# Edge ranking loop on the Vector engine: two windows per trip with a second pair of scratch buffers

A Trainium2 kernel in raw Bass, reviewed for correctness before it was run.

## The reference

~~~python
import numpy as np
import jax
import jax.numpy as jnp
def _softmax(x, axis=-1):
    return jax.nn.softmax(x, axis=axis)
def _gelu(x):
    return jax.nn.gelu(x, approximate=True)
def _silu(x):
    return jax.nn.silu(x)
def _sigmoid(x):
    return jax.nn.sigmoid(x)
def _layernorm(x, axis=-1, eps=1e-05):
    m = jnp.mean(x, axis=axis, keepdims=True)
    v = jnp.var(x, axis=axis, keepdims=True)
    return (x - m) / jnp.sqrt(v + eps)
def _scatter_add(tgt, idx, src, axis=0):
    return tgt.at[idx].add(src)
def _segment_sum(src, seg, n):
    return jax.ops.segment_sum(src, seg, n)
kernel_name = 'mk_gnn_resnorm_d4_gnn_r8_bb705a'
def setup_inputs(seed: int=0):
    np.random.seed(seed)
    _w = jnp.asarray
    def _rec_inputs():
        import jax
        import jax.numpy as jnp
        _gk = jax.random.key(seed)
        x = -0.0003713 + 1 * jax.random.normal(jax.random.fold_in(_gk, 1), (6250, 128), jnp.float32)
        _s = jax.random.randint(jax.random.fold_in(_gk, 2), (100000,), 0, 6250, jnp.int32)
        _d = jax.random.randint(jax.random.fold_in(_gk, 3), (100000,), 0, 6250, jnp.int32)
        _loop = jnp.arange(6250, dtype=jnp.int32)
        src = jnp.concatenate([_s, _d, _loop])
        dst = jnp.concatenate([_d, _s, _loop])
        _o = jnp.argsort(dst, stable=True)
        src = src[_o]
        dst = dst[_o]
        edge_attr_64 = 0.000189758 + 1.00013 * jax.random.normal(jax.random.fold_in(_gk, 12), (206250, 64), jnp.float32)
        edge_type_8 = jax.random.randint(jax.random.fold_in(_gk, 14), (206250,), 0, 8, jnp.int32)
        edge_weight = jax.random.uniform(jax.random.fold_in(_gk, 15), (206250,), jnp.float32, 0.0, 1)
        return (x, src, dst, edge_attr_64, edge_type_8, edge_weight)
    x, src, dst, edge_attr_64, edge_type_8, edge_weight = _rec_inputs()
    def _L0_gnn_setup():
        import jax, jax.numpy as jnp
        import numpy as np
        N_NODES = 12500
        N_EDGES = 400000
        IN_FEATS = 128
        H_FEATS = 128
        NUM_HEADS = 4
        NEG_SLOPE = 0.2
        def gat_layer(h, src, dst, ew, W, al, ar, b, n_nodes):
            H, Dh = al.shape
            feat = (h @ W).reshape(n_nodes, H, Dh)
            el = jnp.sum(feat * al[None], axis=-1)
            er = jnp.sum(feat * ar[None], axis=-1)
            e = jax.nn.leaky_relu(el[src] + er[dst], NEG_SLOPE)
            m = jax.ops.segment_max(e, dst, num_segments=n_nodes)
            m = jnp.where(jnp.isfinite(m), m, 0.0)
            ex = jnp.exp(e - m[dst])
            s = jax.ops.segment_sum(ex, dst, num_segments=n_nodes)
            a = ex / jnp.maximum(s[dst], 1e-20)
            a = a * ew[:, None]
            msg = a[:, :, None] * feat[src]
            out = jax.ops.segment_sum(msg, dst, num_segments=n_nodes)
            out = out + b.reshape(1, H, Dh)
            return jax.nn.elu(out).reshape(n_nodes, H * Dh)
        key = jax.random.key(seed)
        ks = jax.random.split(key, 12)
        d = {}
        d['in_feat'] = jax.random.normal(ks[0], (N_NODES, IN_FEATS), jnp.float32)
        d['edge_weights'] = jax.random.uniform(ks[1], (N_EDGES,), jnp.float32)
        d['src'] = jax.random.randint(ks[2], (N_EDGES,), 0, N_NODES, jnp.int32)
        d['dst'] = jax.random.randint(ks[3], (N_EDGES,), 0, N_NODES, jnp.int32)
        s = 1.0 / np.sqrt(IN_FEATS)
        d['W0'] = jax.random.normal(ks[4], (IN_FEATS, H_FEATS), jnp.float32) * s
        d['attn_l0'] = jax.random.normal(ks[5], (NUM_HEADS, H_FEATS // NUM_HEADS), jnp.float32) * s
        d['attn_r0'] = jax.random.normal(ks[6], (NUM_HEADS, H_FEATS // NUM_HEADS), jnp.float32) * s
        d['bias0'] = jnp.zeros((H_FEATS,), jnp.float32)
        d['W1'] = jax.random.normal(ks[7], (H_FEATS, H_FEATS), jnp.float32) * s
        d['attn_l1'] = jax.random.normal(ks[8], (NUM_HEADS, H_FEATS // NUM_HEADS), jnp.float32) * s
        d['attn_r1'] = jax.random.normal(ks[9], (NUM_HEADS, H_FEATS // NUM_HEADS), jnp.float32) * s
        d['bias1'] = jnp.zeros((H_FEATS,), jnp.float32)
        return d
    _L0_gnn_all = _L0_gnn_setup()
    _L0_gnn_in = {k: v for k, v in _L0_gnn_all.items() if k in ('W0', 'attn_l0', 'attn_r0', 'bias0', 'W1', 'attn_l1', 'attn_r1', 'bias1')}
    del _L0_gnn_all
    def _L1_gnn_setup():
        import jax, jax.numpy as jnp
        import numpy as np
        N = 12500
        NNZ = 200000
        F_IN = 128
        F_OUT = 128
        def _spmm(edge_val, edge_row, edge_col, x, n):
            gathered = edge_val[:, None] * x[edge_col]
            return jax.ops.segment_sum(gathered, edge_row, num_segments=n)
        key = jax.random.key(seed)
        ks = jax.random.split(key, 8)
        return {'features': jax.random.normal(ks[0], (N, F_IN), dtype=jnp.float32), 'edge_val': jax.random.uniform(ks[1], (NNZ,), dtype=jnp.float32), 'W1': jax.random.normal(ks[2], (F_IN, F_OUT), dtype=jnp.float32) * 0.05, 'b1': jax.random.normal(ks[3], (F_OUT,), dtype=jnp.float32) * 0.05, 'W2': jax.random.normal(ks[4], (F_IN, F_OUT), dtype=jnp.float32) * 0.05, 'b2': jax.random.normal(ks[5], (F_OUT,), dtype=jnp.float32) * 0.05, 'edge_row': jax.random.randint(ks[6], (NNZ,), 0, N, dtype=jnp.int32), 'edge_col': jax.random.randint(ks[7], (NNZ,), 0, N, dtype=jnp.int32)}
    _L1_gnn_all = _L1_gnn_setup()
    _L1_gnn_in = {k: v for k, v in _L1_gnn_all.items() if k in ('W1', 'b1', 'W2', 'b2')}
    del _L1_gnn_all
    def _L2_gnn_setup():
        import jax, jax.numpy as jnp
        import numpy as np
        N_NODES = 12500
        N_EDGES = 100000
        IN_CH = 128
        EDGE_CH = 64
        OUT_CH = 128
        EPS = 1e-12
        def l2_normalize(v, axis=-1):
            norm = jnp.sqrt(jnp.sum(v * v, axis=axis, keepdims=True))
            return v / jnp.maximum(norm, EPS)
        key = jax.random.key(seed)
        k1, k2, k3, k4, k5 = jax.random.split(key, 5)
        x = jax.random.normal(k1, (N_NODES, IN_CH), dtype=jnp.float32)
        edge_index = jax.random.randint(k2, (2, N_EDGES), 0, N_NODES, dtype=jnp.int64)
        edge_attr = jax.random.normal(k3, (N_EDGES, EDGE_CH), dtype=jnp.float32)
        fan_in = IN_CH + EDGE_CH
        bound = 1.0 / np.sqrt(fan_in)
        W = jax.random.uniform(k4, (OUT_CH, fan_in), minval=-bound, maxval=bound, dtype=jnp.float32)
        b = jax.random.uniform(k5, (OUT_CH,), minval=-bound, maxval=bound, dtype=jnp.float32)
        return {'x': x, 'edge_index': edge_index, 'edge_attr': edge_attr, 'W': W, 'b': b}
    _L2_gnn_all = _L2_gnn_setup()
    _L2_gnn_in = {k: v for k, v in _L2_gnn_all.items() if k in ('W', 'b')}
    del _L2_gnn_all
    def _L3_gnn_setup():
        import jax, jax.numpy as jnp
        import numpy as np
        N_NODES = 12500
        N_REL = 8
        EMB = 128
        N_EDGES = 200000
        key = jax.random.key(seed)
        k1, k2, k3, k4, k5 = jax.random.split(key, 5)
        node_emb = jax.random.normal(k1, (N_NODES, EMB), dtype=jnp.float32)
        weights = jax.random.normal(k2, (N_REL, EMB, EMB), dtype=jnp.float32) / np.sqrt(EMB)
        src = jax.random.randint(k3, (N_EDGES,), 0, N_NODES, dtype=jnp.int32)
        rel = jax.random.randint(k4, (N_EDGES,), 0, N_REL, dtype=jnp.int32)
        dst = jax.random.randint(k5, (N_EDGES,), 0, N_NODES, dtype=jnp.int32)
        return {'node_emb': node_emb, 'weights': weights, 'src': src, 'rel': rel, 'dst': dst}
    _L3_gnn_all = _L3_gnn_setup()
    _L3_gnn_in = {k: v for k, v in _L3_gnn_all.items() if k in ('weights',)}
    del _L3_gnn_all
    return {'x': x, 'src': src, 'dst': dst, 'edge_attr_64': edge_attr_64, 'edge_type_8': edge_type_8, 'edge_weight': edge_weight, 'L0_gnn_W0': _L0_gnn_in['W0'], 'L0_gnn_attn_l0': _L0_gnn_in['attn_l0'], 'L0_gnn_attn_r0': _L0_gnn_in['attn_r0'], 'L0_gnn_bias0': _L0_gnn_in['bias0'], 'L0_gnn_W1': _L0_gnn_in['W1'], 'L0_gnn_attn_l1': _L0_gnn_in['attn_l1'], 'L0_gnn_attn_r1': _L0_gnn_in['attn_r1'], 'L0_gnn_bias1': _L0_gnn_in['bias1'], 'L1_gnn_W1': _L1_gnn_in['W1'], 'L1_gnn_b1': _L1_gnn_in['b1'], 'L1_gnn_W2': _L1_gnn_in['W2'], 'L1_gnn_b2': _L1_gnn_in['b2'], 'L2_gnn_W': _L2_gnn_in['W'], 'L2_gnn_b': _L2_gnn_in['b'], 'L3_gnn_weights': _L3_gnn_in['weights']}
def reference(x, src, dst, edge_attr_64, edge_type_8, edge_weight, L0_gnn_W0, L0_gnn_attn_l0, L0_gnn_attn_r0, L0_gnn_bias0, L0_gnn_W1, L0_gnn_attn_l1, L0_gnn_attn_r1, L0_gnn_bias1, L1_gnn_W1, L1_gnn_b1, L1_gnn_W2, L1_gnn_b2, L2_gnn_W, L2_gnn_b, L3_gnn_weights):
    import jax
    import jax.numpy as jnp
    def _L0_gnn_ref(in_feat, edge_weights, src, dst, W0, attn_l0, attn_r0, bias0, W1, attn_l1, attn_r1, bias1):
        import jax, jax.numpy as jnp
        import numpy as np
        N_NODES = 12500
        N_EDGES = 400000
        IN_FEATS = 128
        H_FEATS = 128
        NUM_HEADS = 4
        NEG_SLOPE = 0.2
        def gat_layer(h, src, dst, ew, W, al, ar, b, n_nodes):
            H, Dh = al.shape
            feat = (h @ W).reshape(n_nodes, H, Dh)
            el = jnp.sum(feat * al[None], axis=-1)
            er = jnp.sum(feat * ar[None], axis=-1)
            e = jax.nn.leaky_relu(el[src] + er[dst], NEG_SLOPE)
            m = jax.ops.segment_max(e, dst, num_segments=n_nodes)
            m = jnp.where(jnp.isfinite(m), m, 0.0)
            ex = jnp.exp(e - m[dst])
            s = jax.ops.segment_sum(ex, dst, num_segments=n_nodes)
            a = ex / jnp.maximum(s[dst], 1e-20)
            a = a * ew[:, None]
            msg = a[:, :, None] * feat[src]
            out = jax.ops.segment_sum(msg, dst, num_segments=n_nodes)
            out = out + b.reshape(1, H, Dh)
            return jax.nn.elu(out).reshape(n_nodes, H * Dh)
        n = in_feat.shape[0]
        h = gat_layer(in_feat, src, dst, edge_weights, W0, attn_l0, attn_r0, bias0, n)
        h = gat_layer(h, src, dst, edge_weights, W1, attn_l1, attn_r1, bias1, n)
        return h
    def _L1_gnn_ref(features, edge_val, W1, b1, W2, b2, edge_row, edge_col):
        import jax, jax.numpy as jnp
        import numpy as np
        N = 12500
        NNZ = 200000
        F_IN = 128
        F_OUT = 128
        def _spmm(edge_val, edge_row, edge_col, x, n):
            gathered = edge_val[:, None] * x[edge_col]
            return jax.ops.segment_sum(gathered, edge_row, num_segments=n)
        n = features.shape[0]
        Lf = _spmm(edge_val, edge_row, edge_col, features, n)
        inter_feature = Lf * features
        inter_part1 = (Lf + features) @ W1 + b1
        Li = _spmm(edge_val, edge_row, edge_col, inter_feature, n)
        inter_part2 = Li @ W2 + b2
        return inter_part1 + inter_part2
    def _L2_gnn_ref(x, edge_index, edge_attr, W, b):
        import jax, jax.numpy as jnp
        import numpy as np
        N_NODES = 12500
        N_EDGES = 100000
        IN_CH = 128
        EDGE_CH = 64
        OUT_CH = 128
        EPS = 1e-12
        def l2_normalize(v, axis=-1):
            norm = jnp.sqrt(jnp.sum(v * v, axis=axis, keepdims=True))
            return v / jnp.maximum(norm, EPS)
        row, col = (edge_index[0], edge_index[1])
        n_nodes = x.shape[0]
        msg = jnp.concatenate([x[row], edge_attr], axis=1)
        msg = l2_normalize(msg, axis=1)
        sums = jax.ops.segment_sum(msg, col, num_segments=n_nodes)
        counts = jax.ops.segment_sum(jnp.ones((msg.shape[0],), dtype=msg.dtype), col, num_segments=n_nodes)
        agg = sums / jnp.maximum(counts, 1.0)[:, None]
        out = agg @ W.T + b
        return l2_normalize(out, axis=1)
    def _L3_gnn_ref(node_emb, weights, src, rel, dst):
        import jax, jax.numpy as jnp
        import numpy as np
        N_NODES = 12500
        N_REL = 8
        EMB = 128
        N_EDGES = 200000
        n, e = node_emb.shape
        r = weights.shape[0]
        fr = src + n * rel
        vals = jnp.ones(src.shape[0], dtype=node_emb.dtype)
        rowsum = jax.ops.segment_sum(vals, fr, num_segments=r * n)
        vals = vals / rowsum[fr]
        msgs = vals[:, None] * node_emb[dst]
        agg = jax.ops.segment_sum(msgs, fr, num_segments=r * n)
        agg = agg.reshape(r, n, e)
        out = jnp.einsum('rij,rnj->ni', weights, agg)
        return jax.nn.relu(out)
    edge_index = jnp.stack([src, dst])
    x = _layernorm(x + _L0_gnn_ref(x, edge_weight, src, dst, L0_gnn_W0, L0_gnn_attn_l0, L0_gnn_attn_r0, L0_gnn_bias0, L0_gnn_W1, L0_gnn_attn_l1, L0_gnn_attn_r1, L0_gnn_bias1), axis=-1)
    x = _layernorm(x + _L1_gnn_ref(x, edge_weight, L1_gnn_W1, L1_gnn_b1, L1_gnn_W2, L1_gnn_b2, src, dst), axis=-1)
    x = _layernorm(x + _L2_gnn_ref(x, edge_index, edge_attr_64, L2_gnn_W, L2_gnn_b), axis=-1)
    x = _layernorm(x + _L3_gnn_ref(x, L3_gnn_weights, src, edge_type_8, dst), axis=-1)
    return x
_drawn_inputs = setup_inputs
def setup_inputs(seed=0):
    import zlib
    import numpy as np
    out = dict(_drawn_inputs(seed))
    spreads = {'L0_gnn_bias0': (0.0, 0.1), 'L0_gnn_bias1': (0.0, 0.1)}
    factors = {'edge_attr_64': 30.833,
     'L0_gnn_attn_r0': 64.0,
     'L0_gnn_attn_l1': 27.918,
     'L0_gnn_attn_r1': 64.0,
     'L1_gnn_b1': 8.0,
     'L1_gnn_b2': 7.073,
     'L2_gnn_W': 3.0}
    for name, (base, spread) in spreads.items():
        noise = np.random.default_rng([zlib.crc32(name.encode()), seed]).standard_normal(out[name].shape)
        drawn = base * np.exp(spread * noise) if base else spread * noise
        out[name] = jnp.asarray(drawn.astype(out[name].dtype))
    for name, factor in factors.items():
        out[name] = (out[name] * factor).astype(out[name].dtype)
    return out
~~~

## The kernel before

This version passed the check below.

Parts that the change does not touch are left out, as marked.

~~~python
from contextlib import ExitStack
import concourse.bass as bass
from concourse import mybir
F32 = mybir.dt.float32
BF16 = mybir.dt.bfloat16
I32 = mybir.dt.int32
ALU = mybir.AluOpType
ACT = mybir.ActivationFunctionType
AX = mybir.AxisListType.X
At = bass.IndirectOffsetOnAxis
P = 128
NODES, FEAT, HEADS, RELS, ATTR = 6250, 128, 4, 8, 64
DH = FEAT // HEADS
EDGES = 206250
REAL_WIN = -(-NODES // P)
WIN = REAL_WIN + 1
ROWS = WIN * P
PAD_NODE = REAL_WIN * P
LAST_ROWS = NODES - (REAL_WIN - 1) * P
COLS_REAL = -(-EDGES // P)
LAST_COLS = EDGES - (P - 1) * COLS_REAL
SG = 4
COLS = -(-COLS_REAL // SG) * SG + SG
SCAT = COLS // SG
PADS = COLS * P - EDGES
PAIR = 2 * P
G = 8
SLOTS = 4
PAIRS = (EDGES + REAL_WIN * (PAIR - 1)) // PAIR + -(-PADS // PAIR)
GROUPS = -(-PAIRS * 2 // (G * SLOTS)) * SLOTS
TILES = GROUPS * G
GP = G // 2
SHARES = (0, GROUPS * 7 // 20, GROUPS * 14 // 20, GROUPS)
NOWHERE = 200.0
PAIRS_ALL = TILES // 2
PCOLS = -(-PAIRS_ALL // P)
REC = 4
DREC = REC + ATTR
BIG = 1e30
SLOPE = 0.2
R_GAT = FEAT + HEADS
# ... lines 42 to 45 left out
def each_group(eng, body, groups=GROUPS, before=None):
# ... lines 47 to 49 left out
    for g in range(SLOTS):
        body(g, g, 0)
    with eng.Fori(1, rounds - 1) as i:
        before(i * SLOTS)
        for s in range(SLOTS):
# ... lines 55 to 59 left out
class Windows:
    PADS = SLOTS * GP
# ... lines 62 to 67 left out
        sp.dma_start(wins[:, Windows.PADS:Windows.PADS + TILES // 2], table[0:TILES // 2].unsqueeze(0)
                     ).then_inc(landed, 16)
    def take(self, g):
        self.eng.reg_load(self.regs, self.wins[0:1, bass.ds(g * GP + (self.PADS + self.shift * GP), GP * SLOTS)])
        self.at = [self.eng.snap(r, min_val=0, max_val=WIN - 1) for r in self.regs]
    def of(self, s):
        return self.at[s * GP:(s + 1) * GP]
class Chain:
    def __init__(self, eng, sem):
        self.eng, self.sem, self.base, self.n = eng, sem, 0, 0
    def begin(self, base):
        self.base, self.n = base, 0
    def did(self, ins):
        ins.then_inc(self.sem, 1)
        self.n += 1
        return ins
    def wait(self):
        self.eng.wait_ge(self.sem, self.base + self.n)
    def step(self, ins, between=None):
        self.did(ins)
        if between:
            between()
        self.wait()
class Mem:
    def __init__(self, nc, ctx, tag):
        self.nc, self.ctx, self.tag, self.sems = nc, ctx, tag, []
    def sb(self, name, shape, dt=F32):
        return self.ctx.enter_context(self.nc.sbuf_tensor(f"{self.tag}_{name}", shape, dt))
    def ps(self, name, shape, dt=F32):
        return self.ctx.enter_context(self.nc.psum_tensor(f"{self.tag}_{name}", shape, dt))
    def sem(self, name):
        if not self.sems:
            self.ctx.callback(self.zero)
        self.sems.append(self.nc.alloc_semaphore(f"{self.tag}_{name}"))
        return self.sems[-1]
    def zero(self):
        with self.nc.Block() as block:
            @block.gpsimd
            def _(pool):
                for s in self.sems:
                    pool.sem_clear(s)
        for s in self.sems:
            self.nc.release_semaphore(s)
def constants(nc, k, top):
    k.ident = top.sb("ident", [P, P])
    k.ident16 = top.sb("ident16", [P, P], BF16)
    k.count = top.sb("count", [P, P])
    k.before = top.sb("before", [P, P])
    k.ones = top.sb("ones", [P, P])
    k.pick = top.sb("pick", [3 * HEADS, HEADS, P], BF16)
    with ExitStack() as ctx:
        m = Mem(nc, ctx, "const")
        made = m.sem("made")
        block = ctx.enter_context(nc.Block())
        @block.gpsimd
        def _(pool):
            c = Chain(pool, made)
            c.step(nc.gpsimd.memset(k.ident[:], 0.0))
            c.step(nc.gpsimd.memset(k.ones[:], 1.0))
            c.step(nc.gpsimd.memset(k.pick[:], 0.0))
            c.step(nc.gpsimd.affine_select(out=k.ident[:], in_=k.ident[:], compare_op=ALU.not_equal, fill=1.0,
                                           base=0, pattern=[[-1, P]], channel_multiplier=1))
            c.step(nc.gpsimd.iota(k.count[:], pattern=[[1, P]], base=0, channel_multiplier=0,
                                  allow_small_or_imprecise_dtypes=True))
            c.step(nc.gpsimd.affine_select(out=k.before[:], in_=k.ones[:], compare_op=ALU.is_gt, fill=0.0,
                                           base=0, pattern=[[1, P]], channel_multiplier=-1))
            for part in range(3):
                c.step(nc.gpsimd.affine_select(out=k.pick[:], in_=k.pick[:], compare_op=ALU.not_equal, fill=1.0,
                                               base=-HEADS * part, pattern=[[-1, HEADS], [0, P]],
                                               channel_multiplier=1))
            c.step(nc.gpsimd.tensor_copy(k.ident16[:], k.ident[:]))
def sort_edges(nc, k, src, dst, etype, ew, attr):
    with ExitStack() as ctx:
        m = Mem(nc, ctx, "sort")
        t = Kept()
        t.win = {w: m.sb(f"win_{w}", [P, COLS]) for w in "ds"}
        t.row_d = m.sb("row_d", [P, COLS], I32)
        t.hit = m.sb("hit", [P, COLS], I32)
        t.high = m.sb("high", [P, COLS], I32)
        t.run = m.sb("run", [P, COLS])
        t.place = m.sb("place", [P, COLS])
        t.total = m.sb("total", [P, WIN])
        t.pairs = m.sb("pairs", [P, WIN])
        t.pairsi = m.sb("pairsi", [P, WIN], I32)
        t.pend = m.sb("pend", [P, WIN])
        t.pstart = m.sb("pstart", [P, WIN])
        t.base = m.sb("base", [P, WIN])
        t.zero = m.sb("zero", [P, WIN])
        t.pair_no = m.sb("pair_no", [P, PCOLS])
        t.first = m.sb("first", [P, PCOLS])
        t.tables = m.sb("tables", [P, 2, PCOLS], I32)
        t.le = m.sb("le", [P, PCOLS, WIN])
        t.pw = m.sb("pw", [P, PCOLS])
        t.pwi = m.sb("pwi", [P, 2, PCOLS], I32)
        t.sums = m.ps("sums", [P, 2, 512])
        read_edges(nc, k, t, src, dst, etype, ew)
        scatter_by_dst(nc, k, t, attr)
def rank_sums(nc, k, t, pe, counted, summed):
    pe.wait_ge(counted, 1)
    nc.tensor.matmul(t.sums[:, 0, 0:WIN], k.before[:], t.total[:], start=True, stop=True)
    nc.tensor.matmul(t.sums[:, 1, 0:WIN], k.ones[:], t.total[:], start=True, stop=True).then_inc(summed, 1)
def rank_windows(nc, k, t, v, c, n, chain, counted, summed, tiled):
    win = t.win["ds"[n]]
    start = c.base + c.n
    with v.Fori(0, WIN) as i:
        nc.vector.tensor_scalar(t.run[:], win[:], k.count[:, bass.ds(i, 1)], 0.0, ALU.is_equal, ALU.add,
                                accum_out=t.total[:, bass.ds(i, 1)]).then_inc(chain, 1)
        v.wait_ge(chain, i + (start + 1))
    v.sem_inc(counted, 1)
    c.begin(start + WIN)
    v.wait_ge(summed, 1)
    c.step(nc.vector.tensor_scalar(t.pairsi[:], t.sums[:, 1, 0:WIN], float(PAIR - 1), None, ALU.add))
    c.step(nc.vector.tensor_scalar(t.pairsi[:], t.pairsi[:], 8, None, ALU.arith_shift_right))
    c.step(nc.vector.tensor_copy(t.pairs[:], t.pairsi[:]))
    c.step(nc.vector.tensor_tensor_scan(t.pend[:], t.pairs[:], t.zero[:], 0.0, ALU.add, ALU.add))
    c.step(nc.vector.tensor_sub(t.pstart[:], t.pend[:], t.pairs[:]))
    c.step(nc.vector.scalar_tensor_tensor(t.base[:], t.pstart[:], float(PAIR), t.sums[:, 0, 0:WIN],
                                          ALU.mult, ALU.add))
    c.step(nc.vector.tensor_tensor(t.le[:], t.pstart[:].unsqueeze(1).broadcast_to([P, PCOLS, WIN]),
                                   t.pair_no[:].unsqueeze(2).broadcast_to([P, PCOLS, WIN]), ALU.is_le))
    c.step(nc.vector.tensor_reduce(t.pw[:], t.le[:], AX, ALU.add))
    c.step(nc.vector.tensor_scalar(t.pwi[:, n, :], t.pw[:], -1.0, None, ALU.add))
    v.sem_inc(tiled, 1)
def rank_edges(nc, k, t, v, c, n, rows, chain, tick):
    win = t.win["ds"[n]]
    c.step(nc.vector.memset(t.place[:], 0.0))
    start = c.base + c.n
    with v.Fori(0, WIN) as i:
        done = i * 3 + start
        nc.vector.tensor_scalar(t.hit[:], win[:], k.count[:, bass.ds(i, 1)], None, ALU.is_equal).then_inc(chain, 1)
        v.wait_ge(chain, done + 1)
        nc.vector.tensor_tensor_scan(t.run[:], t.hit[:], t.hit[:], t.base[:, bass.ds(i, 1)],
                                     ALU.add, ALU.max).then_inc(chain, 1)
        v.wait_ge(chain, done + 2)
        v.sem_inc(tick, 1)
        nc.vector.copy_predicated(t.place[:], t.hit[:], t.run[:]).then_inc(chain, 1)
        v.wait_ge(chain, done + 3)
        v.sem_inc(tick, 1)
    c.begin(start + 3 * WIN)
    c.step(nc.vector.tensor_scalar(t.hit[:], t.place[:], -1.0, None, ALU.add))
    c.step(nc.vector.tensor_scalar(t.high[:], t.hit[:], 7, None, ALU.arith_shift_right))
    c.step(nc.vector.tensor_scalar(t.hit[:], t.hit[:], P - 1, None, ALU.bitwise_and))
    c.step(nc.vector.tensor_copy(t.run[:], t.high[:]))
    c.step(nc.vector.tensor_copy(t.place[:], t.hit[:]))
    c.step(nc.vector.scalar_tensor_tensor(rows, t.place[:], float(TILES), t.run[:], ALU.mult, ALU.add))
def read_edges(nc, k, t, src, dst, etype, ew):
    with ExitStack() as ctx:
        m = Mem(nc, ctx, "read")
        raw = {w: m.sb(f"raw_{w}", [P, COLS], I32) for w in ("src", "dst", "rel")}
        weight = m.sb("weight", [P, COLS])
        fill = m.sb("fill", [P, TILES // 64, DREC])
        fill_s = m.sb("fill_s", [P, TILES // 8, REC])
        falls = m.sb("falls", [P, 2])
        moved = m.sb("moved", [P, 3, WIN])
        compared, passed, decided = m.sem("compared"), m.sem("passed"), m.sem("decided")
        padded, landed, filled = m.sem("padded"), m.sem("landed"), m.sem("filled")
        counted, summed, tiled, cleared, made, chain, tick = (
            m.sem(x) for x in ("counted", "summed", "tiled", "cleared", "made", "chain", "tick"))
        block = ctx.enter_context(nc.Block())
        @block.sync
        def _(sp):
            sp.wait_ge(padded, 1)
            for name, a in {"dst": dst, "src": src, "rel": etype, "ew": ew}.items():
                to = weight if name == "ew" else raw[name]
                flat = (P - 1) * COLS_REAL
                sp.dma_start(to[0:P - 1, 0:COLS_REAL],
                             a[0:flat].rearrange("(p c) -> p c", p=P - 1)).then_inc(landed, 16)
                sp.dma_start(to[P - 1:P, 0:LAST_COLS],
                             a[flat:EDGES].rearrange("(p c) -> p c", p=1)).then_inc(landed, 16)
            sp.wait_ge(made, 1)
            for j in range(8):
                sp.dma_start(k.rec_s[:, bass.ts(j, TILES // 8), :], fill_s[:]).then_inc(filled, 16)
            sp.wait_ge(filled, 16 * 8)
            sp.wait_ge(landed, 16 * 8)
            sp.wait_ge(decided, 1)
            with sp.If(in_order(nc.sync, k, "read_sp")):
                sp.wait_ge(decided, 1)
            with sp.Else():
                for j in range(64):
                    sp.dma_start(k.rec_d[:, bass.ts(j, TILES // 64), :], fill[:]).then_inc(filled, 16)
                sp.wait_ge(filled, 16 * (64 + 8))
            sp.end_ifs()
        @block.tensor
        def _(pe):
            rank_sums(nc, k, t, pe, counted, summed)
            pe.wait_ge(compared, 1)
            nc.tensor.matmul(t.sums[0:P - 1, 0, 64:65], k.ident[:, 1:P], t.win["d"][:, 0:1],
                             start=True, stop=True).then_inc(passed, 1)
            pe.wait_ge(compared, 2)
            nc.tensor.matmul(t.sums[0:1, 1, 64:65], falls[:, 0:1], k.ones[:, 0:1],
                             start=True, stop=True).then_inc(passed, 1)
        @block.gpsimd
        def _(pool):
            nc.gpsimd.iota(t.pair_no[:], pattern=[[1, PCOLS]], base=0, channel_multiplier=PCOLS,
                           allow_small_or_imprecise_dtypes=True)
            nc.gpsimd.memset(fill_s[:], 0.0)
            nc.gpsimd.memset(fill[:], 0.0).then_inc(cleared, 1)
            pool.wait_ge(cleared, 1)
            nc.gpsimd.memset(fill_s[:, :, 1:2], NOWHERE)
            nc.gpsimd.memset(fill[:, :, 1:2], NOWHERE).then_inc(made, 1)
        @block.vector
        def _(v):
            c = Chain(v, chain)
            for a in (raw["src"], raw["dst"]):
                nc.vector.memset(a[:, COLS_REAL:COLS], PAD_NODE)
                nc.vector.memset(a[P - 32:P, LAST_COLS:COLS_REAL], PAD_NODE)
            for a in (raw["rel"], weight):
                nc.vector.memset(a[:, COLS_REAL:COLS], 0)
                nc.vector.memset(a[P - 32:P, LAST_COLS:COLS_REAL], 0)
            c.did(nc.vector.memset(t.zero[:], 0.0))
            c.wait()
            v.sem_inc(padded, 1)
            v.wait_ge(landed, 16 * 8)
            for w, key, other in (("d", "dst", "src"), ("s", "src", "dst")):
                rec = k.sorted[w]
                c.step(nc.vector.tensor_scalar(t.high[:], raw[key][:], 7, None, ALU.arith_shift_right))
                c.did(nc.vector.tensor_copy(t.run[:], raw[key][:]))
                c.step(nc.vector.tensor_copy(t.win[w][:], t.high[:]))
                c.did(nc.vector.scalar_tensor_tensor(rec[:, 0:COLS, 1], t.win[w][:], -float(P), t.run[:],
                                                     ALU.mult, ALU.add))
                c.did(nc.vector.tensor_copy(rec[:, 0:COLS, 0], raw[other][:]))
                c.did(nc.vector.tensor_copy(rec[:, 0:COLS, 2], weight[:]))
                c.step(nc.vector.tensor_copy(rec[:, 0:COLS, 3], raw["rel" if w == "s" else "dst"][:]))
            v.wait_ge(made, 1)
            rank_windows(nc, k, t, v, c, 0, chain, counted, summed, tiled)
            win = t.win["d"]
            c.step(nc.vector.tensor_tensor(t.run[:, 0:COLS_REAL - 1], win[:, 0:COLS_REAL - 1], win[:, 1:COLS_REAL],
                                           ALU.is_gt))
            c.step(nc.vector.tensor_reduce(falls[:, 0:1], t.run[:, 0:COLS_REAL - 1], AX, ALU.add))
            v.sem_inc(compared, 1)
            v.wait_ge(passed, 1)
            c.step(nc.vector.tensor_tensor(falls[0:P - 1, 1:2], win[0:P - 1, COLS_REAL - 1:COLS_REAL],
                                           t.sums[0:P - 1, 0, 64:65], ALU.is_gt))
            c.step(nc.vector.tensor_add(falls[0:P - 1, 0:1], falls[0:P - 1, 0:1], falls[0:P - 1, 1:2]))
            v.sem_inc(compared, 1)
            v.wait_ge(passed, 2)
            c.step(nc.vector.tensor_scalar(k.in_order[:], t.sums[0:1, 1, 64:65], 0.0, None, ALU.is_equal))
            v.sem_inc(decided, 1)
            ends, shift, rise = (moved[:, n, :] for n in range(3))
# ... lines 307 to 319 left out
            with v.Else():
                rank_edges(nc, k, t, v, c, 0, t.row_d[:], chain, tick)
            v.end_ifs()
def in_order(eng, k, name):
# ... lines 324 to 326 left out
def scatter_by_dst(nc, k, t, attr):
    with ExitStack() as ctx:
# ... lines 329 to 331 left out
        attr_in = [m.sem(f"attr_in{s}") for s in range(SLOTS)]
        counted, summed, tiled, chain, tick, staged, ptick, wrote = (
            m.sem(x) for x in ("counted", "summed", "tiled", "chain", "tick", "staged", "ptick", "wrote"))
        sent = [nc.alloc_semaphore(f"scattered{s}") for s in range(SLOTS)]
        firsts = m.sb("firsts", [1, PAIRS_ALL], I32)
        kept, known, paired_sp, paired_act = (m.sem(x) for x in ("kept", "known", "paired_sp", "paired_act"))
        paired_pool = nc.alloc_semaphore("paired_pool")
# ... lines 339 to 345 left out
        block = ctx.enter_context(nc.Block())
        def load_pairs(eng, regs, share, done):
            groups = SHARES[share + 1] - SHARES[share]
            with eng.Fori(0, groups) as i:
                at = i * GP + SHARES[share] * GP
                eng.reg_load(regs, firsts[0:1, bass.ds(at, GP)])
                for q in range(GP):
                    first = eng.snap(regs[q], min_val=0, max_val=EDGES - PAIR)
                    eng.dma_start(k.sorted["d"][:, bass.ds((at + q) * 2, 2), :].rearrange("p j w -> p (j w)"),
                                  k.natural[bass.ds(first, PAIR), :].rearrange("(p j) w -> p (j w)", p=P)
                                  ).then_inc(done, 16)
            eng.wait_ge(done, 16 * GP * groups)
        @block.scalar
        def _(act):
# ... lines 360 to 424 left out
        def _(v):
            c = Chain(v, chain)
            rank_windows(nc, k, t, v, c, 1, chain, counted, summed, tiled)
            rank_edges(nc, k, t, v, c, 1, k.index[:, 0:COLS], chain, tick)
def scatter_by_src(nc, k, pool, m, first, rounds):
    out = m.sb("scatter_out", [P, SLOTS, SG, REC])
    where = m.sb("scatter_where", [P, SLOTS, SG], I32)
    staged, ptick = m.scatter_sems
    sent, base = k.pool_dma, k.pool_dma_count
    per_slot = SG * 16
    def body(g, s, u):
        if since(g, SLOTS):
            pool.wait_ge(sent[s], u * per_slot + base)
            pool.sem_inc(ptick, 1)
        nc.gpsimd.tensor_copy(out[:, s], k.sorted["s"][:, bass.ds((g + first) * SG, SG), :])
# ... lines 440 to 446 left out
    for s in range(SLOTS):
        pool.wait_ge(sent[s], rounds * per_slot + base)
    k.pool_dma_count += rounds * per_slot
def load_edges(nc, k, order):
    table = k.rec_d if order == "d" else k.rec_s
    by_dst = order == "d"
    with ExitStack() as ctx:
# ... lines 454 to 466 left out
        if by_dst:
            @block.gpsimd
            def _(pool):
                nc.gpsimd.iota(row[:], pattern=[[1, 2]], base=0, channel_multiplier=2,
                               allow_small_or_imprecise_dtypes=True).then_inc(placed, 1)
            @block.vector
# ... lines 473 to 487 left out
            def _(sp):
                for n, a in enumerate((k.pair_win[0], k.pair_skip)):
                    sp.dma_start(of_pair[:, n, :], a[0:PAIRS_ALL].unsqueeze(0).broadcast_to([P, PAIRS_ALL])
                                 ).then_inc(told, 16)
# ... lines 492 to 519 left out
def attention_rows(nc, k, name, nodes, weight, left, right):
    with ExitStack() as ctx:
# ... lines 522 to 533 left out
        def _(sp):
            sp.dma_start(w[:], weight).then_inc(landed, 16)
            for n, a in enumerate((left, right)):
                sp.dma_start(sides[:, n, :], a.rearrange("h d -> (h d)").unsqueeze(0).broadcast_to([P, FEAT])
                             ).then_inc(landed, 16)
# ... lines 539 to 577 left out
def attention_maxima(nc, k, name):
    with ExitStack() as ctx:
# ... lines 580 to 593 left out
        ps_z = m.ps("ps_z", [P, 4, HEADS, P])
        made, padded, landed, chain, tick, bested = (m.sem(x) for x in ("made", "padded", "landed", "chain", "tick", "bested"))
        indexed = [m.sem(f"indexed{s}") for s in range(SLOTS)]
        gathered, base = k.pool_dma, k.pool_dma_count
        stored = [m.sem(f"stored{s}") for s in range(SLOTS)]
        split, hidden, turned, copied, masked, reduced = (
# ... lines 600 to 605 left out
        def _(sp):
            Windows.load(nc, m, sp, wins, k.pair_win[0], landed, padded)
            sp.wait_ge(made, 1)
            def load_index(g, s, u):
                if since(g, SLOTS):
                    sp.wait_ge(gathered[s], u * (16 * G) + base)
                    sp.sem_inc(stick, 1)
                sp.dma_start(slot_index[:, s, :], index[:, bass.ds(g * G, G)]).then_inc(indexed[s], 16)
            def body(g, s, u):
# ... lines 615 to 617 left out
                if ahead(g, 2):
                    load_index(g + 2, (s + 2) % SLOTS, u + (s + 2) // SLOTS)
                sp.wait_ge(gathered[s], u * (16 * G) + (16 * G + base))
                sp.sem_inc(stick, 1)
                sp.dma_start(k.gat_edges[:, bass.ds(g * G, G), :], rows[:, s]).then_inc(stored[s], 16)
# ... lines 623 to 685 left out
        def _(v):
# ... lines 687 to 693 left out
            def reduce(g, s, t):
                v.wait_ge(masked, g * G + (t + 1))
                nc.vector.tensor_reduce(tile_best[:, s % 2, t // 2, t % 2, :], ps_z[:, t % 4], AX,
                                        ALU.max).then_inc(reduced, 1)
            def combine(g, b):
                v.wait_ge(reduced, g * G + G)
                nc.vector.tensor_tensor(pair_best[:, b], tile_best[:, b, :, 0], tile_best[:, b, :, 1],
                                        ALU.max).then_inc(bested, 1)
            def update(g, b, q, win):
                v.wait_ge(bested, g * (GP + 1) + (q + 1))
                at = best[:, bass.ds(win[q], 1), :]
                nc.vector.tensor_tensor(at, at, pair_best[:, b, q:q + 1, :], ALU.max).then_inc(bested, 1)
            def split_part(s, n):
                b = s % 2
# ... lines 708 to 717 left out
            def body(g, s, u):
                b = s % 2
                if not since(g, 1):
                    c.begin(start)
                    v.wait_ge(gathered[0], 16 * G + base)
                    for n in range(5):
                        split_part(0, n)
                c.begin((g + 1) * per + start)
                if since(g, 2):
                    v.wait_ge(masked, g * G - G)
                    v.sem_inc(tick, 1)
                group = rec[:, bass.ds(g * G, G), :]
                for t in range(G):
                    last = nc.vector.tensor_scalar(hide[:, b, t, :], k.count[:], group[:, t, 1:2], -BIG,
                                                   ALU.not_equal, ALU.mult)
                    if t == G - 1:
                        last.then_inc(hidden, 1)
                    if ahead(g, 1) and t < 5:
                        if t == 0:
                            s1, u1 = (s + 1) % SLOTS, u + (s + 1) // SLOTS
                            if since(g, 1):
                                v.wait_ge(turned, g)
                                v.sem_inc(tick, 1)
                            v.wait_ge(gathered[s1], u1 * (16 * G) + (16 * G + base))
                        split_part(s1, t)
                    if since(g, 2) and t == 0:
# ... lines 744 to 759 left out
            c.step(nc.vector.scalar_tensor_tensor(k.pair[:, :, HEADS:2 * HEADS], z[:], SLOPE, z[:],
                                                  ALU.mult, ALU.max))
        k.pool_dma_count += GROUPS // SLOTS * 16 * G
def edge_pass(nc, k, name, order, width, weigh, steps, *, index=None, table=None, stream=None, row_width=FEAT,
              attributes=None, pair=None, func=None, words=1, counts=False, scatter=None):
    with ExitStack() as ctx:
# ... lines 766 to 788 left out
        ps_sum = m.ps("ps_sum", [P, 2, banks, 512])
        gathered, base = k.pool_dma, k.pool_dma_count
        loaded = [m.sem(f"loaded{s}") for s in range(SLOTS)]
        loads = GP if attributes is not None else int(table is None)
# ... lines 793 to 877 left out
        def _(pe):
            pe.wait_ge(landed, 16)
            def turn(g, b):
                pe.wait_ge(hot_made, g + 1)
                pe.sem_inc(etick, 1)
                for half in range(2):
# ... lines 884 to 888 left out
                    last.then_inc(turned, 1)
            def look_up(g, b, win):
                pe.wait_ge(copied, g * 2 + 2)
                pe.sem_inc(etick, 1)
                for t in range(G):
                    last = nc.tensor.matmul(ps_own[:, b, bass.ts(t, 24)], hot_t[:, b, t, :],
                                            parts[:, bass.ds(win[t // 2], 1), :, :].rearrange("p a c w -> p (a c w)"),
                                            start=True, stop=True)
                last.then_inc(owned, 1)
# ... lines 898 to 924 left out
        def _(v):
# ... lines 926 to 941 left out
            start = c.n
            def add(g, s, q, win):
                at = k.acc[:, bass.ds(win[q], 1), 0:width].rearrange("p a w -> p (a w)")
                v.wait_ge(added, g * GP + (q + GP))
                nc.vector.tensor_add(at, at, sums(s % 2, q)).then_inc(added, 1)
            def mark(g, b):
                nc.vector.tensor_tensor(hot[:, b], k.count[:].unsqueeze(1).broadcast_to([P, G, P]),
                                        rec[:, bass.ds(g * G, G), 1:2].broadcast_to([P, G, P]),
                                        ALU.is_equal).then_inc(hot_made, 1)
            own_steps = 1 if pair is not None else 0
            def body(g, s, u):
# ... lines 953 to 971 left out
                if table is not None:
                    v.wait_ge(gathered[s], u * (16 * G) + (16 * G + base))
                    v.sem_inc(vtick, 1)
                if loads:
# ... lines 976 to 993 left out
            for g in (GROUPS - 2, GROUPS - 1):
                win = add_to.of(g + 2 - GROUPS)
                v.wait_ge(summed, g + 1)
                v.sem_inc(vtick, 1)
                for q in range(GP):
                    add(g, g % SLOTS, q, win)
            v.wait_ge(added, GROUPS * GP + GP)
        if table is not None:
# ... lines 1002 to 1004 left out
def weigh_attention(nc):
    def weigh(stage, v, c, add, msg, rows, attrs, own, rec, tmp):
        score, e, ex = tmp[:, 2, :, 0:HEADS], tmp[:, 0, :, 0:HEADS], tmp[:, 1, :, 0:HEADS]
        exw = tmp[:, 3, :, 0:HEADS]
        if stage == 0:
            c.step(nc.vector.tensor_add(score, rows[:, :, FEAT:R_GAT], own[:, :, 0:HEADS]), add)
            c.step(nc.vector.scalar_tensor_tensor(score, score, SLOPE, score, ALU.mult, ALU.max), add)
            c.step(nc.vector.tensor_sub(e, score, own[:, :, HEADS:2 * HEADS]), add)
            return nc.vector.tensor_scalar(e, e, 0.0, None, ALU.min)
# ... lines 1014 to 1018 left out
def weigh_plain(nc, k, relations):
    def weigh(stage, v, c, add, msg, rows, attrs, own, rec, tmp):
# ... lines 1021 to 1023 left out
        if relations:
            last = nc.vector.tensor_tensor(msg[:, :, FEAT:FEAT + RELS], rec[:, :, 3:4].broadcast_to([P, G, RELS]),
                                           k.count[:, 0:RELS].unsqueeze(1).broadcast_to([P, G, RELS]),
                                           ALU.is_equal)
        return last
    return weigh, 0
def attention_end(nc, k, name, bias_in, out):
    with ExitStack() as ctx:
# ... lines 1032 to 1046 left out
        def _(v):
            c = Chain(v, chain)
            v.wait_ge(landed, 16)
            c.step(nc.vector.tensor_scalar(k.per_dst[:], k.acc[:, :, R_GAT], 1.0, None, ALU.max))
            c.step(nc.vector.reciprocal(k.per_dst[:], k.per_dst[:]))
            c.step(nc.vector.tensor_scalar(inv[:], k.acc[:, :, FEAT:R_GAT], 1e-20, None, ALU.max))
            c.step(nc.vector.reciprocal(inv[:], inv[:]))
            heads = lambda a: a.rearrange("p w (h d) -> p w h d", h=HEADS)
# ... lines 1055 to 1059 left out
            c.step(nc.vector.tensor_scalar(low[:], low[:], -1.0, None, ALU.add))
            c.step(nc.vector.scalar_tensor_tensor(out[:], out[:], 0.0, low[:], ALU.max, ALU.add))
def weigh_normed(nc):
    def weigh(stage, v, c, add, msg, rows, attrs, own, rec, tmp):
        squares, inv = tmp[:, 0, :, 0:1], tmp[:, 2, :, 0:1]
        if stage == 0:
            c.step(nc.vector.tensor_mul(msg[:, :, FEAT:FEAT + ATTR], attrs, attrs), add)
            c.step(nc.vector.tensor_reduce(tmp[:, 0, :, 0], msg[:, :, FEAT:FEAT + ATTR], AX, ALU.add), add)
            return nc.vector.tensor_add(squares, squares, rows[:, :, FEAT:FEAT + 1])
        c.step(nc.vector.tensor_scalar(inv, tmp[:, 1, :, 0:1], 1e-12, None, ALU.max))
        c.step(nc.vector.reciprocal(inv, inv))
        nc.vector.tensor_mul(msg[:, :, 0:FEAT], rows[:, :, 0:FEAT], inv.broadcast_to([P, G, FEAT]))
        return nc.vector.tensor_mul(msg[:, :, FEAT:FEAT + ATTR], attrs, inv.broadcast_to([P, G, ATTR]))
    return weigh, 4
def weigh_relation(nc, k):
    def weigh(stage, v, c, add, msg, rows, attrs, own, rec, tmp):
        if stage == 0:
            return None
        c.step(nc.vector.tensor_tensor(tmp[:, 0], rec[:, :, 3:4].broadcast_to([P, G, RELS]),
                                       k.count[:, 0:RELS].unsqueeze(1).broadcast_to([P, G, RELS]), ALU.is_equal))
        c.step(nc.vector.tensor_mul(tmp[:, 1], tmp[:, 0], own))
        c.step(nc.vector.tensor_reduce(tmp[:, 2, :, 0], tmp[:, 1], AX, ALU.add))
# ... lines 1082 to 1107 left out
def turn_weights(nc, k, name, out, pieces):
    with ExitStack() as ctx:
# ... lines 1110 to 1115 left out
        def _(sp):
            for n, (a, _) in enumerate(pieces):
                sp.dma_start(raw[:, n, 0:a.shape[1]], a).then_inc(landed, 16)
        @block.tensor
        def _(pe):
            pe.wait_ge(landed, 16 * len(pieces))
            for n, (a, _) in enumerate(pieces):
                if n >= 2:
                    pe.wait_ge(copied, n - 1)
# ... lines 1125 to 1127 left out
        def _(v):
            for n, (a, to) in enumerate(pieces):
                v.wait_ge(turned, n + 1)
                nc.vector.tensor_copy(to, ps[0:a.shape[1], n % 2, 0:P]).then_inc(copied, 1)
            v.wait_ge(copied, len(pieces))
def dense(nc, k, name, terms, out, biases):
    n_terms = len(terms)
    with ExitStack() as ctx:
# ... lines 1136 to 1144 left out
        def _(sp):
            for n, a in enumerate(biases):
                sp.dma_start(bias[:, n, :], a.unsqueeze(0).broadcast_to([P, FEAT])).then_inc(landed, 16)
        @block.tensor
        def _(pe):
            for g in range(WIN + 1):
                if g < WIN:
                    if g >= 2:
                        pe.wait_ge(copied, g - 1)
                    for n, (nodes, w) in enumerate(terms):
                        last = nc.tensor.transpose(ps_t[0:nodes.shape[2], g % 2, n, :], nodes[:, g, :], k.ident[:])
                    last.then_inc(turn, 1)
                if g >= 1:
                    pe.wait_ge(copied, g)
                    if g >= 3:
                        pe.wait_ge(used, g - 2)
                    for n, (nodes, w) in enumerate(terms):
                        last = nc.tensor.matmul(ps_o[:, (g - 1) % 2, 0:FEAT],
                                                turned[0:nodes.shape[2], (g - 1) % 2, n, :], w,
# ... lines 1164 to 1166 left out
        def _(act):
            for g in range(WIN):
                act.wait_ge(turn, g + 1)
                if g >= 2:
                    act.wait_ge(product, g - 1)
                for n, (nodes, w) in enumerate(terms):
                    q = nodes.shape[2]
                    last = nc.scalar.copy(turned[0:q, g % 2, n, :], ps_t[0:q, g % 2, n, :])
# ... lines 1175 to 1247 left out
def residual_norm(nc, k, name, delta, before=None, result=None, normed=False):
    with ExitStack() as ctx:
# ... lines 1250 to 1261 left out
        def _(v):
# ... lines 1263 to 1265 left out
            if normed:
# ... lines 1267 to 1269 left out
                v.wait_ge(raised, 1)
                c.step(nc.vector.tensor_scalar(stat[:, 0, :], stat[:, 2, :], 1e-12, None, ALU.max))
                c.step(nc.vector.reciprocal(stat[:, 0, :], stat[:, 0, :]))
                c.step(nc.vector.tensor_mul(delta, delta, wide(stat[:, 0, :])))
# ... lines 1274 to 1294 left out
def gnn_kernel(nc, x, src, dst, edge_attr_64, edge_type_8, edge_weight, L0_gnn_W0, L0_gnn_attn_l0, L0_gnn_attn_r0,
# ... lines 1296 to 1298 left out
    k.pool_dma = [nc.alloc_semaphore(f"pool_dma{s}") for s in range(SLOTS)]
    k.pool_dma_count = 0
    def dram(name, shape, dt=F32):
        return nc.dram_tensor(name, shape, dt).ap()
# ... lines 1303 to 1314 left out
    with ExitStack() as outer:
# ... lines 1316 to 1327 left out
        with ExitStack() as ctx:
            m = Mem(nc, ctx, "attention")
            k.h = m.sb("h", [P, WIN, FEAT])
            half = -(-SCAT // SLOTS // 2)
            for n, (w, left, right, bias) in enumerate((
                    (L0_gnn_W0, L0_gnn_attn_l0, L0_gnn_attn_r0, L0_gnn_bias0),
                    (L0_gnn_W1, L0_gnn_attn_l1, L0_gnn_attn_r1, L0_gnn_bias1))):
# ... lines 1335 to 1345 left out
        with ExitStack() as ctx:
# ... lines 1347 to 1352 left out
            def interact(v, c):
                c.did(nc.vector.tensor_add(both[:], k.x[:], k.acc[:, :, 0:FEAT]))
                c.step(nc.vector.tensor_scalar(k.per_rel[:], k.acc[:, :, FEAT:FEAT + RELS], 1.0, None, ALU.max))
                c.did(nc.vector.reciprocal(k.per_rel[:], k.per_rel[:]))
                c.step(nc.vector.tensor_mul(k.acc[:, :, 0:FEAT], k.x[:], k.acc[:, :, 0:FEAT]))
# ... lines 1358 to 1387 left out
        with ExitStack() as ctx:
# ... lines 1389 to 1397 left out
            def relu(v, c):
                c.step(nc.vector.tensor_scalar(k.acc[:], k.acc[:], 0.0, None, ALU.max))
            residual_norm(nc, k, "norm3", k.acc[:], before=relu, result=out)
class Kept:
    pass
def load_weights(nc, k, name, to, weights):
    with ExitStack() as ctx:
# ... lines 1405 to 1407 left out
        def _(sp):
            for n, w in enumerate(weights):
                sp.dma_start(to[:, n, :], w).then_inc(landed, 16)
            sp.wait_ge(landed, 16 * len(weights))
# ... lines 1412 to 1420 left out
_INS = ["x", "src", "dst", "edge_attr_64", "edge_type_8", "edge_weight", "L0_gnn_W0", "L0_gnn_attn_l0",
        "L0_gnn_attn_r0", "L0_gnn_bias0", "L0_gnn_W1", "L0_gnn_attn_l1", "L0_gnn_attn_r1", "L0_gnn_bias1",
        "L1_gnn_W1", "L1_gnn_b1", "L1_gnn_W2", "L1_gnn_b2", "L2_gnn_W", "L2_gnn_b", "L3_gnn_weights"]
def kernel(**inputs):
# ... lines 1425 to 1429 left out
    for name in _INS:
        a = np.ascontiguousarray(inputs[name])
        arrays[f"in_{name}"] = a
        args.append(nc.dram_tensor(f"in_{name}", a.shape, mybir.dt.from_np(a.dtype), kind="ExternalInput").ap())
    out = nc.dram_tensor("out", (NODES, FEAT), F32, kind="ExternalOutput").ap()
# ... lines 1435 to 1438 left out
~~~

## The change

The loop in `rank_edges` gives every edge its place inside its window by comparing, scanning and merging under a mask, once for each of the 50 windows, and it waited for each of the three instructions in turn. The new loop takes two windows per trip. It issues both compares, then both scans, then both predicated copies, so that one window's instruction runs while the other's result drains. The second window uses `t.high` as its mask and a new tile `t.run_b` as its running count, and all waits still go through the `chain` semaphore.

~~~diff
--- before.py
+++ after.py
@@ -144,8 +144,9 @@
         t.row_d = m.sb("row_d", [P, COLS], I32)
         t.hit = m.sb("hit", [P, COLS], I32)
         t.high = m.sb("high", [P, COLS], I32)
         t.run = m.sb("run", [P, COLS])
+        t.run_b = m.sb("run_b", [P, COLS])
         t.place = m.sb("place", [P, COLS])
         t.total = m.sb("total", [P, WIN])
         t.pairs = m.sb("pairs", [P, WIN])
         t.pairsi = m.sb("pairsi", [P, WIN], I32)
@@ -191,18 +192,26 @@
 def rank_edges(nc, k, t, v, c, n, rows, chain, tick):
     win = t.win["ds"[n]]
     c.step(nc.vector.memset(t.place[:], 0.0))
     start = c.base + c.n
-    with v.Fori(0, WIN) as i:
-        done = i * 3 + start
-        nc.vector.tensor_scalar(t.hit[:], win[:], k.count[:, bass.ds(i, 1)], None, ALU.is_equal).then_inc(chain, 1)
-        v.wait_ge(chain, done + 1)
-        nc.vector.tensor_tensor_scan(t.run[:], t.hit[:], t.hit[:], t.base[:, bass.ds(i, 1)],
-                                     ALU.add, ALU.max).then_inc(chain, 1)
-        v.wait_ge(chain, done + 2)
-        v.sem_inc(tick, 1)
-        nc.vector.copy_predicated(t.place[:], t.hit[:], t.run[:]).then_inc(chain, 1)
-        v.wait_ge(chain, done + 3)
+    two = ((t.hit, t.run), (t.high, t.run_b))
+    with v.Fori(0, WIN // 2) as i:
+        done = i * 6 + start
+        for n, (hit, run) in enumerate(two):
+            nc.vector.tensor_scalar(hit[:], win[:], k.count[:, bass.ds(i * 2 + n, 1)], None, ALU.is_equal
+                                    ).then_inc(chain, 1)
+        for n, (hit, run) in enumerate(two):
+            v.wait_ge(chain, done + (n + 1))
+            nc.vector.tensor_tensor_scan(run[:], hit[:], hit[:], t.base[:, bass.ds(i * 2 + n, 1)],
+                                         ALU.add, ALU.max).then_inc(chain, 1)
+        for n, (hit, run) in enumerate(two):
+            v.wait_ge(chain, done + (n + 3))
+            v.sem_inc(tick, 1)
+            if n:
+                v.wait_ge(chain, done + 5)
+                v.sem_inc(tick, 1)
+            nc.vector.copy_predicated(t.place[:], hit[:], run[:]).then_inc(chain, 1)
+        v.wait_ge(chain, done + 6)
         v.sem_inc(tick, 1)
     c.begin(start + 3 * WIN)
     c.step(nc.vector.tensor_scalar(t.hit[:], t.place[:], -1.0, None, ALU.add))
     c.step(nc.vector.tensor_scalar(t.high[:], t.hit[:], 7, None, ALU.arith_shift_right))
~~~

## The check

The check is the build for the chip, then a run in the instruction-level simulator with its race detector on. The run must end, and the outputs must be finite and agree with the reference within bounds. The ways it can end:

A. it passes
B. a data race: two accesses to the same memory (SBUF, PSUM or DRAM) that nothing orders, a PSUM bank conflict among them
C. a semaphore race: a wait that different increments can meet, or an increment or clear that is not ordered with a wait and can change what the wait sees
D. deadlock or hang: instructions wait on each other for ever, whether the build finds the cycle, the simulator stops, or the run times out
E. NaN or inf turns up in an output or on the way
F. wrong values: finite, but they differ from the reference by more than the check allows
G. a read of memory that was never written or still holds another tile's data, or an access out of bounds
H. the build refuses the kernel: no space, an operand or instruction that the hardware rules do not allow, or a check of the builder such as low-precision accumulation
I. the chip stops the program with an error

## The review, before the run

**Trip count and indices.** `REAL_WIN` is ceil(6250/128) = 49, so `WIN` is 50 and `WIN // 2` is 25 with nothing left over. `bass.ds(i * 2 + n, 1)` runs from 0 to 49. That is inside `t.base` (50 columns) and `k.count` (128 columns). Window 49, which holds the pads, is still covered.

**Semaphore counts.** One trip issues six increments of `chain`: two compares, two scans and two copies. `done = i * 6 + start` matches that. After 25 trips the sum is 150, which equals `3 * WIN` in `c.begin(start + 3 * WIN)`, so the chained steps after the loop wait for the right totals. `tick` gets four increments per trip, 100 in all as before, and no shown code waits on it.

**What each wait proves.** The increments in a trip come in this order:
- compare 0 is +1 and compare 1 is +2;
- scan 0 is +3 and scan 1 is +4;
- copy 0 is +5 and copy 1 is +6.

Scan `n` waits for `done + (n + 1)`, so its own mask is complete. Copy `n` waits for `done + (n + 3)`, so its own scan is complete. Copy 1 also waits for `done + 5`, which orders the two writes of `t.place`. The trip ends on `done + 6`, so the next trip's compares cannot overwrite `t.hit` or `t.high` under a copy that still reads them.

**Partial waits.** `done + 1` is waited on while a second increment of `chain` may already be in flight. Both come from the Vector queue, which is strict FIFO, so only compare 0 can supply the first. `turn_weights` already relies on this when it has three or more pieces. The Vector engine can have two `copied` increments in flight while the Tensor engine waits on `n - 1`.

**Overlapping instructions.** The compares share only inputs. Scan 0 writes `t.run` and scan 1 writes `t.run_b`. Copy 0 may overlap scan 1, but it touches `t.place`, `t.hit` and `t.run`, while scan 1 touches `t.high`, `t.run_b` and `t.base`. These sets are disjoint.

**Borrowed `t.high`.** In `read_edges` its last visible use is a source of `t.win[w]`, and a `c.step` completes that before ranking starts. After the loop, `t.high` is rewritten from `t.hit`. No other engine is seen to read it. Some lines of `scatter_by_dst` are not shown, but the old code also wrote `t.high` late in the same call.

**Shadowed `n`.** The inner loops rebind the parameter `n`. `win = t.win["ds"[n]]` is read earlier and nothing after the loop uses `n`. The output goes through `rows`.

**Dtypes and uninitialised reads.** `t.high` is I32 like `t.hit`, and `t.run_b` is F32 like `t.run`. Each is written over its full width before it is read. `t.place` is cleared and waited for first.

**Numerics.** Each edge belongs to exactly one window, so the masks are disjoint and the merged values are identical to those of the old loop.

**Wait placement.** A wait stands directly before a scan, as it did. The waits before a copy and at the end of the trip keep their `sem_inc(tick, 1)`, and the two waits before copy 1 are separated by one.

**Space.** This deserves the least trust, because the outer allocations are not shown. `COLS` is 1616, so `t.run_b` adds 6464 bytes per partition.
- The sort tiles take about 55 KB with it, and `read_edges` adds about 37 KB.
- Two `k.sorted` tiles of 1728 × 4 words would take about 55 KB.
- `k.x`, `k.index` and the constants would take about 36 KB.

That is roughly 183 KB, against the usable 208 KiB that the Trainium skill's SBUF page gives for trn2. `k.acc` seems to be allocated per layer: the last layer passes the whole `k.acc[:]` as the node delta, while the attention layer indexes column `R_GAT`. It should therefore not be live during the sort.

Chances: A 84%, B 3%, C 3%, D 1%, E 0.5%, F 2%, G 1%, H 5%, I 0.5%.

Forecast: A

## The result

The version passed the check.

## Which parts matter

Each of these was run through the same check:

- the change without its part at lines 148 to 148 (from `t.place = m.sb("place", [P, COLS])`) of the kernel before: was refused by the build ("AssertionError: assertion failed: bass.cur_block.is_none() /   line 1332, in gnn_kernel: sort_edges(nc, k, src, dst, edge_type_8, edge_weight, edge_attr_64) /   line 163, in sort_edges: read_edges(nc, k, t, src, dst, etype, ew)")
- the change without its part at lines 195 to 204 (from `with v.Fori(0, WIN) as i:`) of the kernel before: passed the check

## Why

**Masks and scans.** Both compares are issued with no wait between them, which is safe because they share only inputs and write different masks, `t.hit` and `t.high`. Each scan then waits on `v.wait_ge(chain, done + (n + 1))`. The increments of one trip come from one queue that runs strictly in order: compares are +1 and +2, scans +3 and +4, copies +5 and +6. So `done + 1` can only mean that compare 0 has finished, even while compare 1 is in flight.

**Separate scratch.** Copy 0 waits only for scan 0, through `v.wait_ge(chain, done + (n + 3))`, so scan 1 may still be writing. That holds because `two = ((t.hit, t.run), (t.high, t.run_b))` gives scan 1 its own output. With `t.run` in both entries, scan 1 would overwrite the counts that copy 0 reads, and nothing would order the two (not run).

**The shared destination.** Both copies write `t.place`. The line `v.wait_ge(chain, done + 5)` under `if n:` puts copy 1 after copy 0. Without it copy 1 would wait only for +4, its own scan, and two accesses to `t.place` would lack an order (not run). The masks select different edges, so a loss of values is not certain there, but the race detector would have reason to object.

**Between trips.** `v.wait_ge(chain, done + 6)` ends the trip. The next compares therefore cannot overwrite a mask that a copy is still reading.

**Counts.** `WIN` is 50, so 25 trips of six increments give 150. That is the `3 * WIN` in `c.begin(start + 3 * WIN)`. The even value matters. With 51 windows, `WIN // 2` would still give 25 trips, the last window would be skipped, and `c.begin` would claim 153. The first `c.step` after the loop would then wait for `start + 154` when its own increment only reaches `start + 151`, and the Vector queue would stop there (not run).

**Borrowed `t.high`.** Its earlier visible use, as the source of `t.win[w]`, is closed by a `c.step`. After the loop it is written before it is read.

**What the runs decide.** With the new tile kept and the loop left as before, the kernel passed, so the 6464 bytes per partition of `t.run_b` fit. With the loop kept and the tile left out, the build refused the kernel. The likely chain is that `Kept` has no attribute `run_b`, so `rank_edges` fails inside the Vector block of `read_edges`. The unwinding then reaches `Mem.zero`, which opens another `nc.Block()` while one is current. The message names only `bass.cur_block.is_none()` and the calls of `sort_edges` and `read_edges`, so this chain is inferred.

**What stays open.** No run removed a single wait, so none shows which waits the detector would miss. The call for window set `d` stands under `v.Else()` in `read_edges`. The inputs are sorted by `dst`, so `falls` should sum to zero and `k.in_order` should be 1. That branch is then probably not executed, and the pass exercises the loop mainly through `scatter_by_dst`. No timing is shown, so the gain from issuing in pairs is not established.

## On a chip

A simulator pass leaves open whether two unwaited Vector instructions behave on silicon and whether the pairing saves any time. For Vector instructions with no wait between them on trn2, the Trainium skill's VectorE page describes a hang only after an instruction whose two SBUF tensor inputs start in different quadrants. In the code every tile of this loop is used from its first partition, so that case does not arise, but no chip run is shown.

## The review in hindsight

The forecast was right. The deciding step was the numbered list of increments under "What each wait proves". It showed that each wait names the one instruction it needs, and that "Copy 1 also waits for `done + 5`, which orders the two writes of `t.place`."

The place it trusted least was space, with "roughly 183 KB" built partly on assumed outer tiles. The run with the tile but without the loop settled that: the allocation fits.

One real gap remains. The review treats `rank_edges` as one body and does not note that its call for `d` lies under `v.Else()`, behind `k.in_order`. The reference sorts edges by `dst`, so the checked inputs probably never enter that call. Both calls trace the same way on paper, but a pass covers mostly the one in `scatter_by_dst`.

## What to carry to other kernels

When a serial chain of compute instructions on one engine that completes them in order is unrolled into pairs (DMAs give no such order), number the increments in issue order and check that each wait names the exact one it depends on. Give every intermediate that can now be live twice its own buffer, and order the writes to the destination that is still shared. Recount the total after the loop against what the next wait assumes, including whether the trip count divides evenly. Note also which branch the check's inputs take, since the simulated run speaks only for code that ran.
